# A change to a kernel

A Trainium2 kernel in raw Bass. Each change is traced through the code before it is run; then its result is given, and at the end why.

## The inputs

From the reference program:

~~~python
kernel_name = 'mk_decoder_preln_d2_seqx_r4_38a69a'
~~~

The reference program's inputs, by name, type and shape:

~~~text
x: float32 [8, 256, 256]
ctx_768: float32 [8, 256, 192]
L0_attn_Wq: float32 [4, 256, 256]
L0_attn_bq: float32 [4, 256]
L0_attn_Wk: float32 [4, 256, 256]
L0_attn_bk: float32 [4, 256]
L0_attn_Wv: float32 [4, 256, 256]
L0_attn_bv: float32 [4, 256]
L0_attn_Wo: float32 [4, 256, 256]
L0_attn_bo: float32 [4, 256]
L0_attn_W1: float32 [4, 256, 1024]
L0_attn_b1: float32 [4, 1024]
L0_attn_W2: float32 [4, 1024, 256]
L0_attn_b2: float32 [4, 256]
L0_attn_g1: float32 [4, 256]
L0_attn_be1: float32 [4, 256]
L0_attn_g2: float32 [4, 256]
L0_attn_be2: float32 [4, 256]
L0_attn_gf: float32 [256]
L0_attn_bef: float32 [256]
L0_xattn_Wv: float32 [128, 256]
L0_xattn_bv: float32 [128]
L0_xattn_Wt: float32 [128, 192]
L0_xattn_bt: float32 [128]
L0_ffn_gate_w: float32 [256, 8]
L0_ffn_w0: float32 [256, 256]
L0_ffn_b0: float32 [256]
L0_ffn_w1: float32 [256, 256]
L0_ffn_b1: float32 [256]
L1_attn_in_proj_w: float32 [1024, 256]
L1_attn_in_proj_b: float32 [1024]
L1_attn_conv_w: float32 [512, 1, 4]
L1_attn_conv_b: float32 [512]
L1_attn_x_proj_w: float32 [96, 512]
L1_attn_dt_proj_w: float32 [512, 64]
L1_attn_dt_proj_b: float32 [512]
L1_attn_out_proj_w: float32 [256, 512]
L1_attn_out_proj_b: float32 [256]
L1_attn_A_log: float32 [512, 16]
L1_attn_D: float32 [512]
L1_xattn_Wq: float32 [256, 512]
L1_xattn_Wk: float32 [192, 512]
L1_xattn_Wv: float32 [192, 512]
L1_xattn_Wo: float32 [512, 256]
L1_xattn_bo: float32 [256]
L1_ffn_Wr: float32 [256, 8]
L1_ffn_br: float32 [8]
L1_ffn_W1: float32 [8, 256, 1024]
L1_ffn_b1: float32 [8, 1024]
L1_ffn_W2: float32 [8, 1024, 256]
L1_ffn_b2: float32 [8, 256]
~~~

## The kernel

This version passes the check below. Parts that the changes do not touch are left out, as marked.

~~~python
import numpy as np
import concourse.bass as bass
from concourse import mybir
from contextlib import ExitStack
F32 = mybir.dt.float32
BF16 = mybir.dt.bfloat16
I32 = mybir.dt.int32
I16 = mybir.dt.int16
ALU = mybir.AluOpType
ACT = mybir.ActivationFunctionType
AX = mybir.AxisListType.X
P = 128
B, S, D = 8, 256, 256
N = B * S
NT = N // P
KC = D // P
PAIRS = B // 2
TT = 4
W = TT * P
# ... lines 20 to 24 left out
HX, CT, E0 = 128, 192, 8
DI, NS, DTR, KCONV = 512, 16, 64, 4
BC = 2 * NS
IC = DI // P
NG = 2
UNITS = NS // NG * IC
QH, QD = 8, 64
QI = QH * QD
QC = QI // P
NE, EF, CAP = 8, 1024, N * 2 // 8
# ... lines 35 to 41 left out
END_STEPS = 5
HEAD_STEPS, TAIL_STEPS, CROSS_STEPS = 47, 5, 22
# ... lines 44 to 52 stand in the diff
C_MID = C_SLOT + 8
C_LOWER = C_MID + 1
C_ALL = C_LOWER + NE * NE
def shape_constants():
# ... lines 57 to 68 left out
    e = np.arange(NE)
    c[:, C_LOWER:C_ALL] = (e[None, :] < e[:, None]).reshape(1, -1)
    return c
class Steps:
    def __init__(self, eng, sem):
        self.eng, self.sem, self.base, self.n = eng, sem, 0, 0
# ... lines 75 to 78 left out
    def enter(self):
        self.start = self.base + self.n
    def at(self, done):
        self.base, self.n = self.start + done, 0
    def end_loop(self, times):
        assert self.n == self.per, (self.n, self.per)
        self.base, self.n = self.start + times * self.per, 0
    def mark(self, ins):
        self.n += 1
        ins.then_inc(self.sem, 1)
        return self.base + self.n
# ... lines 90 to 93 left out
    def apart(self, ins):
        self.n += 1
        ins.then_inc(self.sem, 1)
        hold(self.eng, self.sem, self.base + self.n)
def hold(eng, sem, value):
    eng.wait_ge(sem, value)
    eng.sem_inc(HELD[0], 1)
# ... lines 101 to 135 left out
def decoder(nc, t, out):
    ctx = ExitStack()
    def sem(name):
        return ctx.enter_context(nc.semaphore(name))
    ts = bass.ts
# ... lines 141 to 144 left out
    hst = keep(NT, D)
    const = keep(C_ALL)
    stats, mv, ve, rstd = keep(TT, 6), keep(TT, 2), keep(TT), keep(TT)
    lgall = keep(NT, 8)
# ... lines 149 to 157 left out
    qkb, qkb1 = a(2 * KC), a(2 * KC)
    b1 = a(FM)
    hbuf, hT = a(TT, D), a(KC, W)
    expq = a(2 * KC, W)
# ... lines 162 to 172 left out
    EARLY = ARENA - (4 * HX + KC * E0 + KC * 2 * D + KC * 2 * DI + IC * (DTR + BC) + DI + IC * D + KC * NE
                     + 2 + 2 * IC + IC * KCONV + 3 * IC + 6 * D + NE + IC * NS)
# ... lines 175 to 179 left out
    w_r = a(KC, NE)
# ... lines 181 to 184 left out
    rows2 = a(4 * D + 2 * D + NE)
    r_gf, r_bef, r_out, r_xo = (rows2[:, i * D:(i + 1) * D] for i in range(4))
    r_pair, r_r = rows2[:, 4 * D:6 * D], rows2[:, 6 * D:6 * D + NE]
# ... lines 188 to 190 left out
    w_q, w_k, w_v, w_o = a(KC, QI), a(2, QI), a(2, QI), a(QC, D)
    uh_2, xn, xnT = a(NG, W), a(TT, D), a(KC, W)
    ctxT = a(2, W)
    STAGE = a.at
    dn = xn
    spare = hst[:, (PAIRS - 2) * TT:PAIRS * TT, :].rearrange("p t d -> p (t d)")
    tT, vT, tsq, vsq = (spare[:, i * W:(i + 1) * W] for i in range(4))
    tn = tsq
    eb = spare.rearrange("p (t d) -> p t d", t=TT)
    xr, xrT = hst[:, (PAIRS - 1) * TT:PAIRS * TT, :], xnT
    a = Arena(arena, STAGE)
    zs, xs, dt, dtx = a(IC, W), a(IC, W), a(IC, W), a(IC, W)
    dtr_bc, more = a(W), a(W)
    steps16 = [one.bitcast(I16).rearrange("p (n t) -> p n t", n=NG) for one in (dtr_bc, more)]
    dtr_bc = dtr_bc[0:DTR + BC, :]
    dtr, bc = dtr_bc[0:DTR, :], dtr_bc[DTR:DTR + BC, :]
    late = a.at
# ... lines 208 to 211 left out
    uh.append(uh_2)
    def chunks_at(at):
        return arena[:, at:at + IC * W].rearrange("p (c t) -> p c t", c=IC)
    xpad = arena[:, units_at:units_at + IC * 2 * (S + KCONV - 1)].rearrange("p (c s t) -> p c s t", c=IC, s=2)
    soft_e, soft_l, soft_d, soft_r = chunks_at(units_at), chunks_at(units_at + IC * W), dtx, chunks_at(late + 2 * NG * W)
    qT, kT, vv = a(QC, W), a(QC, W), a(TT, QI)
    mx, nm, sm = a(4, 2), a(4, 2), a(TT, QH)
    pexp, pT = [a(2, S) for _ in range(2)], [a(4, P) for _ in range(2)]
# ... lines 220 to 227 left out
    above, level = a(NT, NE, NE), a(NT, NE, NE)
    cnt, sel, top = a(NT, NE), a(NT, NE), [a(NT, NE) for _ in range(2)]
    picked, before, rank = a(NT, NE), a(NT, NE), a(NT, NE)
    lt, gate, rk, base, over, place = ([a(NT) for _ in range(2)] for _ in range(6))
# ... lines 232 to 241 left out
    rows_to = nc.dram_tensor("rows_to_experts", (NE * CAP, D), F32, kind="Internal").ap()
    bc_rows = nc.dram_tensor("bc_rows", (BC, W), F32, kind="Internal").ap()
    rows_back = nc.dram_tensor("rows_from_experts", (NE * CAP, D), F32, kind="Internal").ap()
    pa = [ctx.enter_context(nc.psum_tensor(f"pa{i}", [P, 512], F32)) for i in range(4)]
    pt = [ctx.enter_context(nc.psum_tensor(f"pt{i}", [P, 512], F32)) for i in range(2)]
    po = [ctx.enter_context(nc.psum_tensor(f"po{i}", [P, 512], F32)) for i in range(2)]
# ... lines 248 to 253 stand in the diff
    bvo_in, ln1_in, ln2_in = sem("bvo_in"), sem("ln1_in"), sem("ln2_in")
    dve_step, pool_step, act_step = sem("dve_step"), sem("pool_step"), sem("act_step")
# ... lines 256 to 260 left out
    qk_done, min_ready, exp_ready = sem("qk_done"), sem("min_ready"), sem("exp_ready")
# ... lines 262 to 270 left out
    w_cross_in = sem("w_cross_in")
    w_in_2, ctx_in, a_exp, a_ready = sem("w_in_2"), sem("ctx_in"), sem("a_exp"), sem("a_ready")
# ... lines 273 to 279 stand in the diff
    dtp_done, soft_ready, dt_ready, bc_kept = (sem(n) for n in ("dtp_done", "soft_ready", "dt_ready", "bc_kept"))
    rows_in, starts_ready = [sem(f"rows_in{j}") for j in range(2)], sem("starts_ready")
    da_ready, scan_done, hc_ready, ysum_done, yg_ready, proj_done = (
        sem(n) for n in ("da_ready", "scan_done", "hc_ready", "ysum_done", "yg_ready", "proj_done"))
    s2_done, nm_ready, pexp_ready = (sem(n) for n in ("s2_done", "nm_ready", "pexp_ready"))
    pT_done, pT_out, av2_done, at2_ready, wo2_done = (sem(n) for n in ("pT_done", "pT_out", "av2_done", "at2_ready", "wo2_done"))
    route_done, wo2_out = sem("route_done"), sem("wo2_out")
    u_ready, dtx_ready = sem("u_ready"), sem("dtx_ready")
    at2T_done, at2T_out = sem("at2T_done"), sem("at2T_out")
    xr_ready = sem("xr_ready")
    soft_e_ready, soft_u_ready, abs_ready, relu_ready = sem("soft_e_ready"), sem("soft_u_ready"), sem("abs_ready"), sem("relu_ready")
    logits_ready, sel_ready, rank_done, lt_ready, gexp_ready, places_ready = (
        sem(n) for n in ("logits_ready", "sel_ready", "rank_done", "lt_ready", "gexp_ready", "places_ready"))
# ... lines 293 to 307 left out
    def _(sp):
# ... lines 309 to 312 left out
        def layer_weights(l, first):
# ... lines 314 to 317 left out
            for tile, name in ((wq, "L0_attn_Wq"), (wk, "L0_attn_Wk"), (wv, "L0_attn_Wv")):
                sp.dma_start(tile, t[name][l].rearrange("(k p) n -> p k n", p=P)).then_inc(qkv_w_in, 16)
            after(kf_ready, KC)
            sp.dma_start(qkb, t["qk_bias"][l]).then_inc(qkv_w_in, 16)
# ... lines 322 to 340 left out
        for dst, name in ((w_sv, "sim_wv"), (w_gate, "gate"), (w_pair, "pair_w"), (w_in, "ssm_in"), (w_xp, "ssm_xp"),
                          (w_out, "ssm_out"), (w_r, "L1_ffn_Wr")):
            sp.dma_start(dst, t[name].rearrange("(k p) n -> p k n", p=P)).then_inc(w_in_2, 16)
        sp.dma_start(w_st[:, 0, :], t["sim_wt"][0:P, :]).then_inc(w_in_2, 16)
        sp.dma_start(w_st[DTR:P, 1, :], t["sim_wt"][P:CT, :]).then_inc(w_in_2, 16)
        for dst, name in ((w_dt, "ssm_dt"), (cols, "cols"), (acol, "a_log")):
            sp.dma_start(dst, t[name]).then_inc(w_in_2, 16)
# ... lines 348 to 351 left out
        for dst, name in ((w_q, "L1_xattn_Wq"), (w_o, "L1_xattn_Wo")):
            sp.dma_start(dst, t[name].rearrange("(k p) n -> p k n", p=P)).then_inc(w_cross_in, 16)
        for dst, name in ((w_k, "L1_xattn_Wk"), (w_v, "L1_xattn_Wv")):
            sp.dma_start(dst[:, 0, :], t[name][0:P, :]).then_inc(w_cross_in, 16)
            sp.dma_start(dst[0:CT - P, 1, :], t[name][P:CT, :]).then_inc(w_cross_in, 16)
        def context(p, first, more, done):
            sp.dma_start(first, t["ctxT"][0:P, ts(p, W)]).then_inc(done, 16)
            sp.dma_start(more, t["ctxT"][P:CT, ts(p, W)]).then_inc(done, 16)
        def spread_rows(p):
# ... lines 361 to 366 left out
            for g in range(NS // NG):
# ... lines 368 to 371 left out
                for first, tile in ((0, Bs[g % 2]), (NS, Cs[g % 2])):
# ... lines 373 to 379 stand in the diff
            if p < PAIRS - 1:
# ... lines 381 to 399 left out
        for e in range(2, NE):
# ... lines 401 to 403 left out
        for e in range(NE - 2, NE):
# ... lines 405 to 410 left out
    def _(pool):
        step = Steps(pool, pool_step)
        def deviations(n, c, k):
            hold(pool, var_ready, n)
# ... lines 415 to 417 left out
        hold(pool, const_in, 16)
# ... lines 419 to 421 left out
        nc.gpsimd.tensor_copy(hbuf, hst[:, 0:TT, :]).then_inc(hbuf_ready, 1)
# ... lines 423 to 427 left out
        def layer(n, attn, ffn, end, after):
            m = n - 1
            if attn:
                la, p = attn
            if after is not None:
                hold(pool, h_ready, 2 * n + 4)
                hold(pool, ht_done, 2 * n + 2)
                nc.gpsimd.tensor_copy(hbuf, hst[:, ts(after, TT), :]).then_inc(hbuf_ready, 1)
            if ffn:
                groups = 4 * m if end is None else 4 * m + end
                step.at(groups)
                lf = ffn[0]
                for s in range(2):
# ... lines 441 to 446 stand in the diff
            if attn:
# ... lines 448 to 454 stand in the diff
                    deviations(PAIRS + groups + 2 + s + 1, 2 * s, 2)
# ... lines 456 to 459 left out
        pool.sem_inc(xf_kept, 1)
        step.enter()
        def send_rows(first, end, places):
# ... lines 463 to 465 left out
            for i in range(first, end):
                for k in range(2):
                    nc.gpsimd.indirect_dma_start(
                        out=rows_to, out_offset=bass.IndirectOffsetOnAxis(ap=into[k][:, i:i + 1], axis=0), in_=hst[:, i, :], in_offset=None,
                        bounds_check=NE * CAP - 1, oob_is_err=False).then_inc(scattered, 16)
        def mixer(p, q, n):
# ... lines 472 to 483 left out
            if q is not None:
                deviations(GROUPS + groups + more + 1, 0, TT)
                hold(pool, xr_ready, q + 1)
                if p is None:
                    pool.sem_inc(xf_kept, 1)
                else:
                    nc.gpsimd.tensor_copy(hst[:, ts(q, TT), :], xr).then_inc(xf_kept, 1)
            if n is not None:
                hold(pool, dt_ready, 2 * n + 2)
# ... lines 493 to 496 left out
        for k in range(2):
            for j in range(2):
                pool.wait_ge(ye_kept[j], 16 * (NE // 2 - 1 + (1 - j if k == 0 else 1)))
            pool.wait_ge(order_ready, 2)
            rows = CAP * (NE - 1 + k)
# ... lines 502 to 507 left out
    def _(act):
        def layer(n, attn, ffn, end, after):
            m = n - 1
            def evacuate(k, dst, src):
                act.wait_ge(tr_done, 4 * n + k + 1)
                nc.scalar.copy(dst, src).then_inc(tr_out, 1)
            def input_evacuated(n, k):
                act.wait_ge(ht_done, 2 * n + k + 1)
                nc.scalar.copy(hT[:, k, :], po[k][:, :]).then_inc(ht_out, 1)
            def exponentials(first, end):
                for j in range(first, end):
                    act.wait_ge(min_ready, 4 * n + j + 1)
                    nc.scalar.activation(expq[:, j, :], expq[:, j, :], ACT.Exp).then_inc(exp_ready, 1)
            if not ffn:
# ... lines 522 to 525 left out
            if ffn:
                for s in range(2):
                    act.wait_ge(ytr_done, 2 * m + s + 1)
                    nc.scalar.copy(yT[:, :, s * S:(s + 1) * S], pt[s][:, :].rearrange("p (k t) -> p k t", k=KC)).then_inc(ytr_out, 1)
            if attn:
                exponentials(KC, 2 * KC)
            if ffn:
                act.wait_ge(w1_in, 32 * ffn[0] + 32)
            for half in range(2):
                if ffn:
                    for i in range(FM // 2 * half, FM // 2 * (half + 1)):
                        act.wait_ge(up_done, FM * m + i + 1)
                        nc.scalar.activation(gT[:, i, :], pa[(i + 2) % 4][:, :], ACT.Gelu, bias=b1[:, i:i + 1]).then_inc(gelu_ready, 1)
# ... lines 539 to 541 left out
            def weighed(tile):
                act.wait_ge(av_done, 4 * n + tile + 1)
                nc.scalar.copy(num[tile % 2], po[tile % 2][:, :].rearrange("p (b q) -> p b q", b=H // HB)).then_inc(num_out, 1)
# ... lines 545 to 562 left out
        step = Steps(act, act_step)
# ... lines 564 to 569 left out
        def mixer(p, q, n):
            heads, tails, ends = begun(p, q)
            def part(u):
                act.wait_ge(head_done, len(HEAD) * n + u + 1)
                return (bank_head if p is not None else late_banks[u % 4])[:, :]
# ... lines 575 to 580 left out
            def rows_out(u, s):
                nc.scalar.copy(xnT[:, :, s * S:(s + 1) * S], part(u).rearrange("p (k t) -> p k t", k=KC)).then_inc(head_a, 1)
# ... lines 583 to 616 left out
            def x_half(c):
                act.wait_ge(in_done, 8 * n + c + 1)
                a_(xpad[:, c, :, 3:3 + S], x_banks[c][:, :].rearrange("p (s t) -> p s t", s=2), ACT.Identity,
                   bias=in_b[:, c:c + 1]).then_inc(in_out, 1)
            def z_half(c):
                act.wait_ge(in_done, 8 * n + IC + c + 1)
                a_(zs[:, c, :], z_banks[c][:, :], ACT.Silu, bias=in_b[:, IC + c:IC + c + 1]).then_inc(in_out, 1)
# ... lines 624 to 632 stand in the diff
            def past_start(tile):
                return tile.rearrange("p n (s t) -> p (n s) t", s=2)[:, :, 1:]
            def decay_exp(i, p):
                g, c = i // IC, i % IC
                if i < IC:
                    act.wait_ge(dt_ready, 2 * p + 1 + i // 2)
                if i >= len(dA):
                    act.wait_ge(scan_done, UNITS * p + i - len(dA) + 1)
                for n in range(NG):
                    last = a_(past_start(dA[i % len(dA)])[:, 2 * n:2 * n + 2, :], dt[:, c, :].rearrange("p (s t) -> p s t", s=2)[:, :, 1:],
                              ACT.Exp, scale=acol[:, c, NG * g + n:NG * g + n + 1])
                return step.mark(last)
            def decay_steps(i, exped, p):
                step.passed(exped)
                if i == 0:
                    act.wait_ge(bc_kept, 16 * p + 16)
                if i >= 2:
                    act.wait_ge(da_ready, UNITS * p + i - 1)
                return step.mark(a_(past_start(steps16[i % 2]), past_start(dA[i % len(dA)]), ACT.Relu, scale=-DECAY_STEPS, bias=const[:, C_MID:C_MID + 1]))
            def decay_value(i, stepped):
                step.passed(stepped)
                a_(past_start(dA[i % len(dA)]), past_start(steps16[i % 2]), ACT.Copy, scale=-1.0 / DECAY_STEPS, bias=DECAY_TOP).then_inc(da_ready, 1)
            def cross(i):
                if i % 2 == 0 and 1 <= i // 2 <= 16:
# ... lines 657 to 660 left out
                        act.wait_ge(pT_done, 16 * q + u - 1)
                    for b in range(2):
# ... lines 663 to 668 stand in the diff
                    if u >= 2:
                        act.wait_ge(av2_done, 16 * q + u - 1)
                    nc.scalar.copy(pT[u % 2], bank_tr[:, :].rearrange("p (b i) -> p b i", b=4)).then_inc(pT_out, 1)
                if i % 8 == 3 and i >= 11:
                    act.wait_ge(at2T_done, 4 * q + (i - 11) // 8 + 1)
# ... lines 674 to 684 stand in the diff
                        cross(i)
                    if n is not None:
# ... lines 687 to 712 left out
            if n is not None:
# ... lines 714 to 720 left out
                nc.scalar.copy(dtr_bc, xp_bank[0:DTR + BC, :]).then_inc(xp_out, 1)
                z_half(1)
                for c in range(IC):
                    act.wait_ge(dtp_done, IC * n + c + 1)
                    a_(soft_e[:, c, :], dt_banks[c][:, :], ACT.Abs, bias=dt_b[:, c:c + 1]).then_inc(abs_ready, 1)
                act.wait_ge(abs_ready, IC * n + IC)
                halves = [slice(0, IC // 2), slice(IC // 2, IC)]
                for half in halves:
# ... lines 729 to 753 stand in the diff
            for j in range(2):
                for s in range(2):
                    act.wait_ge(tr3_done, 4 * q + 2 * j + s + 1)
                    nc.scalar.copy(xgT[:, :, s * S:(s + 1) * S], pt[s][:, :].rearrange("p (k t) -> p k t", k=KC)).then_inc(tr3_out, 1)
                act.wait_ge(we_in[j], 64 * q + 64)
                for m in range(EF // P):
                    act.wait_ge(up3_done, 16 * q + 8 * j + m + 1)
                    a_(gTe[:, m, :], pa[m % 4][:, :], ACT.Gelu, bias=b1e[j][:, m:m + 1]).then_inc(gelu3_ready, 1)
    @block.vector
    def _(dve):
        step = Steps(dve, dve_step)
        v = nc.vector
        def normalise(n, c, src, dst):
# ... lines 767 to 773 left out
            for i, one in enumerate(src):
                last = v.tensor_scalar(dst[i], one, mv[:, c + i, 0:1], rstd[:, c + i:c + i + 1], ALU.subtract, ALU.mult)
# ... lines 776 to 780 left out
        def first_rows(p):
            step.at(p)
            at = [bass.ds(p * TT + i, 1) for i in range(TT)]
            normalise(p + 1, 0, [xst[:, j, :].rearrange("p a d -> p (a d)") for j in at],
                      [hst[:, j, :].rearrange("p a d -> p (a d)") for j in at]).then_inc(h_ready, 2)
# ... lines 786 to 793 left out
        def layer(n, attn, ffn, end, after):
            m = n - 1
            ended = 0 if end is None else end
            step.at(n * ATTN_STEPS + m * FFN_STEPS + ended * END_STEPS if ffn else 0)
# ... lines 798 to 804 left out
            def scaled(group, s, rows, dst, gamma):
                dve.wait_ge(rstd_ready, PAIRS + 4 * m + ended + group + 1)
                for i in (2 * s, 2 * s + 1):
# ... lines 808 to 813 stand in the diff
                dve.wait_ge(h_ready, 2 * PAIRS + 2 * m)
                for s in range(2):
                    dve.wait_ge(wo_done, 2 * m + s + 1)
                    v.tensor_tensor(two(r1, s), pa[s][:, :].rearrange("p (t d) -> p t d", t=2), two(xb, s), ALU.add)\
                        .then_inc(r1_ready, 1)
                for s in range(2):
# ... lines 820 to 825 stand in the diff
            if attn:
# ... lines 827 to 836 stand in the diff
                        .then_inc(qf_ready if j < KC else kf_ready, 1)
# ... lines 838 to 841 left out
                for s in range(2):
                    dve.wait_ge(v_done, 2 * n + s + 1)
                    for i in range(2):
                        last = v.tensor_tensor(vaug[:, 2 * s + i, :, 0:HD],
                                               po[s][:, ts(i, D)].rearrange("p (h e) -> p h e", h=H),
                                               vecs[:, V_BV, :].rearrange("p (h e) -> p h e", h=H), ALU.add)
                    last.then_inc(vaug_ready, 1)
                for i in range(2 * KC):
                    dve.wait_ge(kv_done, 4 * n + i + 1)
                    v.tensor_tensor(kvm[:, i // KC, i % KC, :], pa[(i + 2) % 4][:, 0:KC * P], head_mask, ALU.mult)\
                        .then_inc(kvm_ready, 1)
            def mask_scores(tile):
                if tile >= 2:
                    dve.wait_ge(av_done, 4 * n + tile - 1)
                for g in range(4):
                    i = 4 * tile + g
                    dve.wait_ge(sc_done, 16 * n + i + 1)
                    v.tensor_tensor(scm[:, i % 8, :, :], pa[g][:, :].rearrange("p (h q) -> p h q", h=4),
                                    tri.unsqueeze(1).broadcast_to([P, 4, P]), ALU.mult).then_inc(scm_ready, 1)
            def divide(tile):
                dve.wait_ge(numT_done, 4 * n + tile + 1)
                num = pt[tile % 2][:, :].rearrange("p (h e) -> p h e", h=H)
# ... lines 864 to 867 left out
            def ffn_residual(s):
                dve.wait_ge(down_done, 2 * m + s + 1)
                dve.wait_ge(yb_ready, 2 * m + s + 1)
                v.tensor_tensor(two(r1, s), po[s][:, :].rearrange("p (t d) -> p t d", t=2), two(yb, s), ALU.add).then_inc(down_out, 1)
                dve.wait_ge(down_out, 2 * m + s + 1)
                statistics(s, r1)
            def ffn_normalised(s):
                scaled(2 + s, s, r1, r1, V_G2)
                v.tensor_tensor(hst[:, bass.ds(pf * TT + 2 * s, 2), :], two(r1, s), row(V_BE2, 2), ALU.add).then_inc(h_ready, 1)
            if attn:
                mask_scores(0)
            if ffn:
                ffn_residual(0)
            if attn:
                mask_scores(1)
            if ffn:
                ffn_residual(1)
            if attn:
                mask_scores(2)
                divide(0)
            if ffn:
                ffn_normalised(0)
            if attn:
                mask_scores(3)
                divide(1)
            if ffn:
                ffn_normalised(1)
            if attn:
                divide(2)
                divide(3)
            if end is not None:
                dve.wait_ge(w_in_2, W2_IN)
                hold(dve, h_ready, 2 * PAIRS + 2 * m + 2)
                rows_of = [hst[:, bass.ds(end * TT + i, 1), :].rearrange("p a d -> p (a d)") for i in range(TT)]
                pair = hst[:, ts(end, TT), :]
# ... lines 903 to 989 left out
        def mixer(p, q, n):
# ... lines 991 to 996 left out
            def wide(r, n):
                return r.unsqueeze(1).broadcast_to([P, n, r.shape[1]])
# ... lines 999 to 1049 left out
            def head(i):
                if i == 0:
                    statistics(rows_of(n))
                if i == 1:
                    if p is not None:
                        dve.wait_ge(tail_tr, p)
# ... lines 1056 to 1129 left out
            def convolved(c):
                dve.wait_ge(in_out, 8 * n + c + 1)
                dst = xs[:, c, :].rearrange("p (s t) -> p s t", s=2)
# ... lines 1133 to 1142 left out
            def step_sizes():
# ... lines 1144 to 1151 left out
                dve.wait_ge(relu_ready, IC * n + IC)
# ... lines 1153 to 1173 left out
            if p is not None:
                for c in range(IC):
                    dve.wait_ge(ysum_done, UNITS * p + UNITS - IC + c + 1)
                    step.after(v.scalar_tensor_tensor(dtx[:, c, :], xs[:, c, :], skip[:, c:c + 1], pa[c][:, :], ALU.mult, ALU.add))
# ... lines 1178 to 1184 left out
            if p is not None:
# ... lines 1186 to 1191 left out
                v.tensor_tensor(pair, pair, wide(r_out, TT), ALU.add).then_inc(xc_ready, 1)
                hold(dve, xc_ready, p + 1)
                statistics(rows)
            if q is not None:
                cross(UNITS + 3)
                dve.wait_ge(wo2_out, 4 * q + 4)
                step.apart(v.tensor_tensor(xst[:, ts(q, TT), :], xst[:, ts(q, TT), :], wide(r_xo, TT), ALU.add))
            if p is not None:
                if q is not None:
                    dve.wait_ge(tail_tr, p)
# ... lines 1202 to 1204 left out
            if n is not None:
                for c in range(IC):
                    dve.wait_ge(abs_ready, IC * n + c + 1)
                    v.tensor_scalar(dt[:, c, :], dt_banks[c][:, :], dt_b[:, c:c + 1], 0.0, ALU.add, ALU.max).then_inc(relu_ready, 1)
            if q is not None:
                scaled(cross_group + 1, rows_of(q), [xr[:, i, :] for i in range(TT)]).then_inc(xr_ready, 1)
            if n is not None:
# ... lines 1212 to 1218 stand in the diff
            assert step.n == want, (step.n, want)
        ssm_and_cross(dve, mixer)
# ... lines 1221 to 1227 left out
        def experts_out(q, first):
            for j in range(2):
# ... lines 1230 to 1232 left out
                for s in range(2):
                    dve.wait_ge(down3_done[j], 2 * q + s + 1)
                    v.tensor_tensor(two(ye[j], s), po[s][:, :].rearrange("p (t d) -> p t d", t=2),
                                    b2e[j].unsqueeze(1).broadcast_to([P, 2, D]), ALU.add).then_inc(ye_ready[j], 1)
        experts_out(0, True)
        with dve.Fori(1, NE // 2) as q:
# ... lines 1239 to 1249 left out
    def _(pe):
        mm = nc.tensor.matmul
        def transposed(dst, src):
            return nc.tensor.transpose(dst, src, ident)
        pe.wait_ge(const_in, 16)
        def layer(n, attn, ffn, end, after):
            m = n - 1
            def scores(tile):
                for e in range(4):
                    for g in range(4):
# ... lines 1260 to 1263 left out
                        last = mm(pa[g][:, ts(e, P)], keys, qf[ts(g, 32), c, ts(tile, P)], start=True, stop=True)
                        if e == 3:
                            last.then_inc(sc_done, 1)
            def weigh(tile):
                if tile >= 2:
                    pe.wait_ge(num_out, 4 * n + tile - 1)
                elif ffn:
                    pe.wait_ge(down_out, 2 * m + tile + 1)
                s, bank = tile // 2, po[tile % 2]
                for b in range(H // HB):
                    c, half = b // 2, b % 2
                    if tile % 2:
                        mm(bank[:, ts(b, P)], kvm[:, s, c, ts(half, P)], qf[:, c, ts(tile, P)], start=True, stop=True)
                    for j in range(HB):
# ... lines 1278 to 1281 left out
                        last = mm(bank[ts(j, VA), ts(b, P)], vaug[:, tile, h, :], scm[:, (4 * tile + g) % 8, e, :],
# ... lines 1283 to 1327 left out
            def values(s):
                for i in range(2):
                    for k in range(KC):
                        last = mm(po[s][:, ts(i, D)], hT[:, k, ts(2 * s + i, P)], wv[:, k, :], start=k == 0, stop=k == KC - 1)
                last.then_inc(v_done, 1)
# ... lines 1333 to 1338 left out
            if attn:
# ... lines 1340 to 1343 left out
                pe.wait_ge(qkv_w_in, 64 * la + 64)
                pe.wait_ge(ht_out, 2 * n + 2)
                for j in range(2 * KC):
# ... lines 1347 to 1352 left out
                    last.then_inc(qk_done, 1)
# ... lines 1354 to 1414 left out
        def ranks(first, end, ready):
# ... lines 1416 to 1418 left out
            mm(pa[1][:, at], ones, flat_sel[:, at], start=True, stop=True).then_inc(rank_done, 1)
        def mixer(p, q, n):
            heads, tails, ends = begun(p, q)
            late_base = LATE * tails + LATE_X * ends
# ... lines 1423 to 1430 left out
            def text():
# ... lines 1432 to 1434 left out
                mm(bank, w_st[DTR:P, 1, :], ctxN_more, start=False, stop=True).then_inc(head_done, 1)
            def text_norm():
                bank = part(1)
                pe.wait_ge(head_a, HEAD_A * n + 1)
                mm(bank, ones, tsq, start=True, stop=True).then_inc(head_done, 1)
# ... lines 1440 to 1452 left out
            def visual_norm():
                bank = part(5)
                pe.wait_ge(head_a, HEAD_A * n + 5)
                for i in range(TT):
                    last = mm(bank[:, i:i + 1], vsq[:, ts(i, P)], ones[:, 0:1], start=True, stop=True)
                last.then_inc(head_done, 1)
            def dots(s):
                bank = part(6 + s)
                pe.wait_ge(head_a, HEAD_A * n + 5)
                for i in range(2):
                    last = mm(bank[:, ts(i, S)], vT[:, ts(2 * s + i, P)], tT[:, s * S:(s + 1) * S], start=True, stop=True)
                last.then_inc(head_done, 1)
            def gates():
                bank = part(10)
                pe.wait_ge(head_a, HEAD_A * n + 8)
                for i in range(TT):
                    for c in range(KC):
                        last = mm(bank[:, ts(i, E0)], xnT[:, c, ts(i, P)], w_gate[:, c, :], start=c == 0, stop=c == KC - 1)
                last.then_inc(head_done, 1)
            def expert_pair(i):
                bank = part(11 + i)
                for c in range(KC):
                    last = mm(bank, xnT[:, c, ts(i, P)], w_pair[:, c, :], start=c == 0, stop=c == KC - 1)
                last.then_inc(head_done, 1)
            def in_half(m, bank):
                for c in range(KC):
                    last = mm(bank[:, :], w_in[:, c, ts(m, P)], xnT[:, c, :], start=c == 0, stop=c == KC - 1)
# ... lines 1480 to 1505 left out
            def state_sum(i):
                g, c = i // IC, i % IC
                pe.wait_ge(hc_ready, UNITS * p + i + 1)
                for n in range(NG):
                    last = mm(pa[c][:, :], ident, uh[i % len(uh)][:, n, :], start=g == 0 and n == 0, stop=g == NS // NG - 1 and n == NG - 1)
                last.then_inc(ysum_done, 1)
            def scores2(u):
# ... lines 1513 to 1517 left out
                for b in range(2):
                    last = mm(bank_score[:, b * S:(b + 1) * S], qT[ts(e, QD), 2 * j + b, ts(tile, P)],
                              kT[ts(e, QD), 2 * j + b, (tile // 2) * S:(tile // 2 + 1) * S], start=True, stop=True)
                last.then_inc(s2_done, 1)
            def weights_transposed(u):
                pe.wait_ge(pexp_ready, 16 * q + u + 1)
                if u:
# ... lines 1525 to 1530 stand in the diff
                last.then_inc(pT_done, 1)
# ... lines 1532 to 1537 stand in the diff
                    for k in range(2):
# ... lines 1539 to 1556 stand in the diff
                for c in range(KC):
                    for i in range(2):
                        last = transposed(bank[:, ts(2 * c + i, P)], xn[:, 2 * s + i, ts(c, P)])
# ... lines 1560 to 1566 stand in the diff
            def cross_scores(i):
                if i % 2 == 0 and i // 2 < 16:
                    scores2(i // 2)
            def cross(i):
                if i % 2 == 1 and i // 2 < 16:
# ... lines 1572 to 1577 stand in the diff
                    pe.wait_ge(pT_out, 16 * q + min(4 * tile + 5, 16))
                    for c in range(QC):
                        last = transposed(bank_tr[:, ts(c, P)], at2[:, ts(c, P)])
                    last.then_inc(at2T_done, 1)
                if i % 8 == 3 and i >= 11:
# ... lines 1583 to 1585 left out
                    for c in range(QC):
                        last = mm(bank_score[:, 0:D], at2T[:, c, :], w_o[:, c, :], start=c == 0, stop=c == QC - 1)
                    last.then_inc(wo2_done, 1)
            if p is not None:
                pe.wait_ge(soft_e_ready, 2 * p + 2)
                pe.wait_ge(relu_ready, IC * p + IC)
# ... lines 1592 to 1610 left out
            if p is not None:
# ... lines 1612 to 1614 left out
                for s in range(2):
                    for i in range(2):
                        for c in range(IC):
                            last = mm(proj_banks[s][:, ts(i, D)], dtx[:, c, ts(2 * s + i, P)], w_out[:, c, :], start=c == 0, stop=c == IC - 1)
# ... lines 1619 to 1621 left out
            if n is not None:
# ... lines 1623 to 1625 left out
                for c in range(IC):
                    pe.wait_ge(xs_ready, IC * n + c + 1)
                    last = mm(xp_bank[0:DTR + BC, :], w_xp[:, c, :], xs[:, c, :], start=c == 0, stop=c == IC - 1)
# ... lines 1629 to 1632 left out
                for c in range(IC):
# ... lines 1634 to 1639 left out
                    mm(dt_banks[c][:, :], w_dt[:, ts(c, P)], dtr, start=True, stop=True).then_inc(dtp_done, 1)
            if p is not None:
                pe.wait_ge(proj_added, 2 * p + 2)
            if q is not None:
                pe.wait_ge(wo2_out, 4 * q + 4)
# ... lines 1645 to 1650 stand in the diff
                for m in range(4):
                    if n is not None and m >= 2:
                        pe.wait_ge(in_out, 8 * n + 5 + m)
                    keys(m)
# ... lines 1655 to 1685 stand in the diff
            for j in range(2):
                pe.wait_ge(xg_in[j], 16 * q + 16)
                for s in range(2):
                    if j:
                        pe.wait_ge(tr3_out, 4 * q + s + 1)
                    for c in range(KC):
                        for i in range(2):
                            last = transposed(pt[s][:, ts(2 * c + i, P)], xg[j][:, 2 * s + i, ts(c, P)])
# ... lines 1694 to 1696 left out
                for m in range(EF // P):
                    if m >= 4:
                        pe.wait_ge(gelu3_ready, 16 * q + 8 * j + m - 3)
                    for c in range(KC):
                        last = mm(pa[m % 4][:, :], w1e[j][:, c, ts(m, P)], xgT[:, c, :], start=c == 0, stop=c == KC - 1)
# ... lines 1702 to 1704 left out
                for s in range(2):
                    for i in range(2):
                        for m in range(EF // P):
                            if s == 0 and i == 0:
                                pe.wait_ge(gelu3_ready, 16 * q + 8 * j + m + 1)
                            last = mm(po[s][:, ts(i, D)], gTe[:, m, ts(2 * s + i, P)], w2e[j][:, m, :], start=m == 0, stop=m == EF // P - 1)
                    last.then_inc(down3_done[j], 1)
        experts(0, True)
        with pe.Fori(1, NE // 2) as q:
            experts(q, False)
    ctx.close()
def host_arrays(inputs):
# ... lines 1717 to 1727 left out
    arrays["b1e_cols"] = f["L1_ffn_b1"].reshape(NE, EF // P, P).transpose(0, 2, 1)
# ... lines 1729 to 1733 left out
    arrays |= {
        "ctxT": f["ctx_768"].reshape(N, CT).T,
# ... lines 1736 to 1760 left out
~~~

## The check

Each version is built for the chip and then run in the instruction-level simulator with its race detector on. The run must end, and the outputs must be finite and agree with the reference within bounds. A version can fail by a data race, a semaphore race, a deadlock, NaN or inf, wrong values, a read of memory that it has not written, or a refusal by the build. The simulator fills memory that was never written with NaN and refuses most reads of bytes that still belong to an earlier tile.

## Change 1, to the kernel above

~~~diff
--- before.py
+++ after.py
@@ -44,9 +44,10 @@
 ACT_STEPS = 2 * UNITS
 CROSS_SLOTS = 36
 ROUTED_EARLY = 43
+VALUE_COPIES = (0, 1, 6, 8)
 HEAD = "AAAAAAVVAAVVVVVAA"
 HEAD_A, HEAD_V = HEAD.count("A"), HEAD.count("V")
-LATE, LATE_X = 14, 2
+LATE, LATE_X = 10, 2
 C_ID, C_TRI, C_STRICT, C_ONES, C_BD = 0, 128, 256, 384, 512
 C_EVEN = C_BD + KC * P
 C_ODD, C_MHALF, C_SLOT = C_EVEN + 1, C_EVEN + 2, C_EVEN + 6
@@ -248,6 +249,7 @@
     bank_head, bank_score, bank_tr, bank_av = pt[0], pt[1], po[0], po[1]
     x_banks, z_banks = (pt[0], pa[0], pa[1], pa[2]), (pa[0], pa[2], pt[0], pt[1])
     proj_banks, xp_bank = (pa[3], pt[0]), pa[1]
+    value_banks, route_banks, route_bank = (po[1], po[1], po[0], po[0]), (pa[2], pa[3]), pa[2]
     dt_banks, late_banks = (pa[3], pa[0], pa[1], pa[2]), (po[0], po[1], pt[0], pt[1])
     const_in, x_in = sem("const_in"), [sem(f"x_in{p}") for p in range(PAIRS)]
     qkv_w_in, wo_in, w1_in, w2_in = sem("qkv_w_in"), sem("wo_in"), sem("w1_in"), sem("w2_in")
@@ -273,7 +275,8 @@
     xn_ready, xc_ready, xf_kept = sem("xn_ready"), sem("xc_ready"), sem("xf_kept")
     ctxn_in, head_done, head_a, head_v = sem("ctxn_in"), sem("head_done"), sem("head_a"), sem("head_v")
     ge_ready, sil_ready = sem("ge_ready"), sem("sil_ready")
-    late_done, late_out, tail_tr, kv_used = sem("late_done"), sem("late_out"), sem("tail_tr"), sem("kv_used")
+    late_done, late_out, tail_tr = sem("late_done"), sem("late_out"), sem("tail_tr")
+    v2_done, v2_out = sem("v2_done"), sem("v2_out")
     proj_added = sem("proj_added")
     in_done, in_out, conv_ready, xs_ready, xp_done, xp_out = (
         sem(n) for n in ("in_done", "in_out", "conv_ready", "xs_ready", "xp_done", "xp_out"))
@@ -373,7 +376,7 @@
                     sp.dma_start(tile, bc_rows[first + g * NG:first + g * NG + NG, :].partition_broadcast(P)).then_inc(rows_in[g % 2], 16)
                 if g == 2:
                     if p:
-                        sp.wait_ge(kv_used, p)
+                        sp.wait_ge(v2_done, TT * p)
                     context(p, ctxT[:, 0, :], ctxT[0:CT - P, 1, :], ctx_in)
         context(0, ctxN, ctxN_more, ctxn_in)
         for p in range(PAIRS):
@@ -441,6 +444,8 @@
                     deviations(PAIRS + groups + s + 1, 2 * s, 2)
             if ffn:
                 hold(pool, ln2_in, 16 * lf + 16)
+                if attn:
+                    hold(pool, min_ready, 4 * n + 2)
                 for s in range(2):
                     hold(pool, y_ready, 2 * m + s + 1)
                     nc.gpsimd.tensor_tensor(two(yb, s), two(y, s), row(V_B2, 2), ALU.add).then_inc(yb_ready, 1)
@@ -448,7 +453,6 @@
                 hold(pool, bvo_in, 16 * la + 16)
                 if ffn:
                     hold(pool, r1_ready, 2 * m + 2)
-                    hold(pool, min_ready, 4 * n + 1)
                 nc.gpsimd.tensor_tensor(xb, hst[:, ts(p, TT), :], row(V_BO, TT), ALU.add).then_inc(xb_ready, 1)
             if ffn:
                 for s in range(2):
@@ -624,9 +628,9 @@
             def conv_silu(c):
                 act.wait_ge(conv_ready, IC * n + c + 1)
                 a_(xs[:, c, :], xs[:, c, :], ACT.Silu).then_inc(xs_ready, 1)
-            def late(k, dst, bank=None):
+            def late(k, dst, bank):
                 act.wait_ge(late_done, LATE * tails + LATE_X * ends + k + 1)
-                bank = (late_banks[k % 4] if bank is None else bank)[:, :]
+                bank = bank[:, :]
                 if len(dst.shape) == 3:
                     bank = bank.rearrange("p (k t) -> p k t", k=KC)
                 nc.scalar.copy(dst, bank).then_inc(late_out, 1)
@@ -663,6 +667,10 @@
                         last = a_(pexp[u % 2][:, b, :], bank_score[:, b * S:(b + 1) * S], ACT.Exp, bias=nm[:, u % 4, b:b + 1], scale=SCALE,
                                   accum_out=sm[:, tile, h0 + 2 * b:h0 + 2 * b + 1])
                     last.then_inc(pexp_ready, 1)
+                if i in VALUE_COPIES:
+                    m = VALUE_COPIES.index(i)
+                    act.wait_ge(v2_done, TT * q + m + 1)
+                    nc.scalar.copy(vv[:, m, :], value_banks[m][:, :]).then_inc(v2_out, 1)
                 if i % 2 == 1 and 0 <= (i - 3) // 2 < 16:
                     u = (i - 3) // 2
                     act.wait_ge(pT_done, 16 * q + u + 1)
@@ -674,11 +682,11 @@
                     nc.scalar.copy(at2T, bank_tr[:, :].rearrange("p (k t) -> p k t", k=QC)).then_inc(at2T_out, 1)
             if p is not None:
                 step.at(ACT_STEPS * p + 2)
-                stepped = step.base
                 for i in range(UNITS):
                     if i + 1 < UNITS:
                         exped = decay_exp(i + 1, p)
-                    decay_value(i, stepped)
+                    if i:
+                        decay_value(i, stepped)
                     if i + 1 < UNITS:
                         stepped = decay_steps(i + 1, exped, p)
                     if q is not None:
@@ -729,25 +737,25 @@
                     a_(soft_e[:, half], soft_e[:, half], ACT.Exp, scale=-1.0).then_inc(soft_e_ready, 1)
                 z_half(2)
                 z_half(3)
+            if q is not None:
+                for s in range(2):
+                    late(s, xrT[:, :, s * S:(s + 1) * S], route_banks[s])
+            if n is not None:
                 for k, half in enumerate(halves):
                     act.wait_ge(soft_u_ready, 2 * n + k + 1)
                     a_(soft_l[:, half], soft_d[:, half], ACT.Ln).then_inc(soft_ready, 1)
+            routed = LATE_X if q is not None else 0
             if p is not None:
                 for k in range(4):
-                    late(k, kT[:, k, :])
-                for s in range(2):
-                    late(4 + s, xnT[:, :, s * S:(s + 1) * S])
-                for k in range(4):
-                    late(6 + k, qT[:, k, :])
+                    late(routed + k, kT[:, k, :], late_banks[k])
+                for s in range(2):
+                    late(routed + 4 + s, xnT[:, :, s * S:(s + 1) * S], late_banks[s])
             if n is not None:
                 step.at(ACT_STEPS * n)
-                decay_steps(0, decay_exp(0, n), n)
+                decay_value(0, decay_steps(0, decay_exp(0, n), n))
             if p is not None:
                 for k in range(4):
-                    late(10 + k, vv[:, k, :])
-            if q is not None:
-                for s in range(2):
-                    late((LATE if p is not None else 0) + s, xrT[:, :, s * S:(s + 1) * S], pt[s])
+                    late(routed + 6 + k, qT[:, k, :], late_banks[(6 + k) % 4])
         ssm_and_cross(act, mixer)
         top_gates(NT - TT, NT, 2)
         with act.Fori(0, NE // 2) as q:
@@ -808,6 +816,9 @@
                     last = v.tensor_scalar(dst[:, i, :], rows[:, i, :], mv[:, i, 0:1], rstd[:, i:i + 1], ALU.subtract, ALU.mult)
                 step.after(last)
                 step.after(v.tensor_tensor(two(dst, s), two(dst, s), row(gamma, 2), ALU.mult))
+            def capped(j):
+                dve.wait_ge(qk_done, 4 * n + j + 1)
+                v.tensor_scalar(expq[:, j, :], pa[(j + 2) % 4][:, :], qkb[:, j:j + 1], 0.0, ALU.add, ALU.min).then_inc(min_ready, 1)
             if ffn:
                 lf, pf = ffn
                 dve.wait_ge(xb_ready, m + 1)
@@ -820,6 +831,9 @@
                     dve.wait_ge(r1_ready, 2 * m + s + 1)
                     statistics(s, r1)
                 dve.wait_ge(ln1_in, 16 * lf + 16)
+                if attn:
+                    dve.wait_ge(qkv_w_in, 64 * attn[0] + 64)
+                    capped(0)
                 for s in range(2):
                     scaled(s, s, r1, y, V_G1)
                     v.tensor_tensor(two(y, s), two(y, s), row(V_BE1, 2), ALU.add).then_inc(y_ready, 1)
@@ -827,10 +841,11 @@
                 la = attn[0]
                 dve.wait_ge(qkv_w_in, 64 * la + 64)
                 step.after(v.tensor_scalar(qkb1, qkb, 1.0, None, ALU.add))
+                if not ffn:
+                    capped(0)
                 for j in range(2 * KC):
-                    dve.wait_ge(qk_done, 4 * n + j + 1)
-                    v.tensor_scalar(expq[:, j, :], pa[(j + 2) % 4][:, :], qkb[:, j:j + 1], 0.0, ALU.add, ALU.min).then_inc(min_ready, 1)
-                for j in range(2 * KC):
+                    if j + 1 < 2 * KC:
+                        capped(j + 1)
                     dve.wait_ge(exp_ready, 4 * n + j + 1)
                     dst = (qf if j < KC else kf)[:, j % KC, :]
                     v.scalar_tensor_tensor(dst, pa[(j + 2) % 4][:, :], qkb1[:, j:j + 1], expq[:, j, :], ALU.add, ALU.max)\
@@ -1212,7 +1227,7 @@
                 step_sizes()
             if q is not None:
                 dve.wait_ge(route_done, q + 1)
-                v.tensor_tensor(lgall[:, ts(q, TT), :], po[0][:, 0:TT * NE].rearrange("p (t e) -> p t e", t=TT), wide(r_r, TT), ALU.add)\
+                v.tensor_tensor(lgall[:, ts(q, TT), :], route_bank[:, 0:TT * NE].rearrange("p (t e) -> p t e", t=TT), wide(r_r, TT), ALU.add)\
                     .then_inc(logits_ready, 1)
             want = (HEAD_STEPS if n is not None else 0) + (TAIL_STEPS if p is not None else 0) + (CROSS_STEPS if q is not None else 0)
             want += ROUTED_EARLY if p is None and n is None else 0
@@ -1525,6 +1540,8 @@
                     pe.wait_ge(pT_out, 16 * q + u)
                 if u >= 5 and u % 4 == 1:
                     pe.wait_ge(at2T_out, 4 * q + u // 4)
+                if u in (2, 3):
+                    pe.wait_ge(v2_out, TT * q + u + 1)
                 for b in range(2):
                     for k in range(2):
                         last = transposed(bank_tr[:, ts(2 * b + k, P)], pexp[u % 2][:, b, ts(k, P)])
@@ -1532,6 +1549,8 @@
             def weigh2(u):
                 tile, h0 = u // 4, 4 * (u % 4 // 2) + u % 2
                 pe.wait_ge(pT_out, 16 * q + u + 1)
+                if u == 0:
+                    pe.wait_ge(v2_out, TT * q + 2)
                 if u % 4 == 0 and tile:
                     pe.wait_ge(at2_ready, 4 * q + tile)
                 for b in range(2):
@@ -1539,18 +1558,21 @@
                         last = mm(bank_av[:, ts(h0 + 2 * b, QD)], pT[u % 2][:, 2 * b + k, :],
                                   vv[:, 2 * (tile // 2) + k, ts(h0 + 2 * b, QD)], start=k == 0, stop=k == 1)
                 last.then_inc(av2_done, 1)
+            routed = LATE_X if q is not None else 0
             def late_bank(k):
                 if k >= 4:
-                    pe.wait_ge(late_out, late_base + k - 3)
+                    pe.wait_ge(late_out, late_base + routed + k - 3)
                 return late_banks[k % 4][:, :]
             def keys(m):
                 bank = late_bank(m)
                 mm(bank, w_k[:, 0, ts(m, P)], ctxT[:, 0, :], start=True, stop=False)
                 mm(bank, w_k[0:CT - P, 1, ts(m, P)], ctxT[0:CT - P, 1, :], start=False, stop=True).then_inc(late_done, 1)
             def values(m):
-                bank = late_bank(10 + m)
+                bank = value_banks[m][:, :]
+                if m == 1:
+                    pe.wait_ge(v2_out, TT * q + 1)
                 mm(bank, ctxT[:, 0, ts(m, P)], w_v[:, 0, :], start=True, stop=False)
-                mm(bank, ctxT[0:CT - P, 1, ts(m, P)], w_v[0:CT - P, 1, :], start=False, stop=True).then_inc(late_done, 1)
+                mm(bank, ctxT[0:CT - P, 1, ts(m, P)], w_v[0:CT - P, 1, :], start=False, stop=True).then_inc(v2_done, 1)
             def tail_transposed(s):
                 bank = late_bank(4 + s)
                 pe.wait_ge(xn_ready, 3 * heads + tails + (3 if n is not None else 0) + 1)
@@ -1560,7 +1582,7 @@
                 last.then_inc(late_done, 1)
             def queries(m):
                 bank = late_bank(6 + m)
-                pe.wait_ge(late_out, late_base + 6)
+                pe.wait_ge(late_out, late_base + routed + 6)
                 for c in range(KC):
                     last = mm(bank, w_q[:, c, ts(m, P)], xnT[:, c, :], start=c == 0, stop=c == KC - 1)
                 last.then_inc(late_done, 1)
@@ -1572,6 +1594,8 @@
                     weights_transposed(i // 2)
                 if i % 2 == 0 and 1 <= i // 2 <= 16:
                     weigh2(i // 2 - 1)
+                if i in (0, 1, 4, 6):
+                    values((0, 1, 4, 6).index(i))
                 if i % 8 == 2 and i >= 10:
                     tile = i // 8 - 1
                     pe.wait_ge(at2_ready, 4 * q + tile + 1)
@@ -1645,6 +1669,16 @@
             if n is not None:
                 in_half(IC + 2, z_banks[2])
                 in_half(IC + 3, z_banks[3])
+            if q is not None:
+                pe.wait_ge(xr_ready, q + 1)
+                if n is not None:
+                    pe.wait_ge(abs_ready, IC * n + IC)
+                    pe.wait_ge(relu_ready, IC * n + IC)
+                for s in range(2):
+                    for c in range(KC):
+                        for i in range(2):
+                            last = transposed(route_banks[s][:, ts(2 * c + i, P)], xr[:, 2 * s + i, ts(c, P)])
+                    last.then_inc(late_done, 1)
             if p is not None:
                 pe.wait_ge(w_cross_in, CROSS_W_IN)
                 pe.wait_ge(ctx_in, 32 * p + 32)
@@ -1655,31 +1689,21 @@
                 for s in range(2):
                     tail_transposed(s)
                 pe.sem_inc(tail_tr, 1)
+            if q is not None:
+                pe.wait_ge(late_out, late_base + routed)
+                for i in range(TT):
+                    for c in range(KC):
+                        last = mm(route_bank[:, ts(i, NE)], xrT[:, c, ts(i, P)], w_r[:, c, :], start=c == 0, stop=c == KC - 1)
+                last.then_inc(route_done, 1)
+            if p is not None:
                 for m in range(4):
                     queries(m)
-                for m in range(4):
-                    values(m)
-                pe.sem_inc(kv_used, 1)
-            if q is not None:
-                pe.wait_ge(xr_ready, q + 1)
-                if p is not None:
-                    pe.wait_ge(late_out, late_base + 12)
-                for s in range(2):
-                    for c in range(KC):
-                        for i in range(2):
-                            last = transposed(pt[s][:, ts(2 * c + i, P)], xr[:, 2 * s + i, ts(c, P)])
-                    last.then_inc(late_done, 1)
-                pe.wait_ge(late_out, late_base + (LATE if p is not None else 0) + 2)
-                for i in range(TT):
-                    for c in range(KC):
-                        last = mm(po[0][:, ts(i, NE)], xrT[:, c, ts(i, P)], w_r[:, c, :], start=c == 0, stop=c == KC - 1)
-                last.then_inc(route_done, 1)
-                if p is not None:
+                if q is not None:
                     pe.wait_ge(logits_ready, q + 1)
             if n is not None:
                 pe.wait_ge(in_out, 8 * n + 8)
             if p is not None:
-                pe.wait_ge(late_out, late_base + LATE)
+                pe.wait_ge(late_out, late_base + routed + LATE)
         ssm_and_cross(pe, mixer)
         ranks(NT - TT, NT, 2)
         def experts(q, first):
~~~

### Trace

1. The diff, hunk by hunk:
   - Constants: `VALUE_COPIES` is added, and `LATE` goes 14 to 10.
   - Banks: `value_banks` = po[1], po[1], po[0], po[0]; `route_banks` = pa[2], pa[3]; `route_bank` = pa[2].
   - Semaphores: `kv_used` goes, `v2_done` and `v2_out` come.
   - SP: the context reload waits on `v2_done`.
   - Pool: the `min_ready` hold moves from xb to yb, with value 4n+2.
   - ACT: `late` takes its bank explicitly; value copies sit in `cross`; `decay_value(0)` moves to the previous mixer's end; the xrT copies move ahead of the key copies.
   - DVE: `capped(j)` runs one ahead of the kernel-feature step; the logits are read from pa[2].
   - PE: value matmuls move into `cross`; route transposes come before the keys; the route matmul comes after the tail transposes and before the queries.

2. Context reload. SP waits `v2_done` at TT*p before loading pair p. In a mixer with q = p-1, the four `values` calls raise it to 4q+4 = 4p. For p=1 that is 4, reached at PE slot 6, so the old ctxT has been read. Group 2 serves units 8 to 11, and slot 6 comes before those. The count closes this.

3. Value banks.
   - Slot 0 writes po[1]. Slot 1 waits `v2_out` at 4q+1 before rewriting it. Slot 2, `weigh2(0)`, waits 4q+2 before using po[1] as bank_av.
   - Slot 4: `weigh2(1)` waits `pT_out` at 16q+2, so transpose 1 has left po[0]; then `values(2)` writes po[0].
   - Slot 5: `weights_transposed(2)` waits 4q+3, given by ACT at i=6 after pexp 2, which that same transpose already needs.
   - Slot 6: `weigh2(2)` waits `pT_out` 16q+3, then `values(3)` writes po[0]. Slot 7 waits 4q+4, given by ACT at i=8.
   - No cycle shows: ACT's pT copy of u=2 is at i=7, after the m=2 copy at i=6.
   - Chunks 2 and 3 of vv are first read by tile 2, u=8, well after slot 7.

4. Could vv be overwritten while an earlier pair still reads it? ACT's copy waits on a `v2_done` that PE raises after the previous pair's `weigh2(15)`. The Trainium skill's TensorE page states that MATMULs complete in program order, so those reads are over.

5. Layer hunk. Does `capped(0)` before y stall? It needs `qk_done` 4n+1, and the bias load is covered by `qkv_w_in` 64*la+64. PE's layer order is partly left out, so that point is not fully visible; ACT, though, takes the ytr copies before `exponentials(KC, ...)`. Pool's 4n+2 hold needs `capped(1)`, which DVE reaches without waiting on yb; `yb_ready` is first needed in `ffn_residual`. On the printed lines Pool and DVE do not block each other.

6. The decay move. `decay_value(0, decay_steps(0, ...))` passes the marked step before reading steps16, and raises `da_ready` to 32n+1 early. The loop skips i=0 with `if i:` and starts at `step.at(ACT_STEPS * p + 2)`, two marks already made. Counts agree.

7. Late counts in a mixer with p and q: `late_base`, then 2 route transposes, 4 keys, 2 tail transposes, 4 queries, 12 in all. ACT copies in the same order with k = 0, 1, 2..5, 6, 7, 8..11. LATE + LATE_X = 12, so the bases agree. The final wait `late_base + routed + LATE` is 12 as well.

8. Route banks. Before writing pa[2] and pa[3], PE waits `abs_ready` and `relu_ready` in full, so both readers of dt_banks are done. pa[3] as a projection bank is covered by the earlier `proj_added` wait. The route matmul's rewrite of pa[2] follows `late_out` at late_base+2. The read by DVE is covered by `route_done`, and PE's later `logits_ready` wait precedes the next state sums in pa[2].

9. Which SBUF bytes do those copies fill? The declaration reads `xr, xrT = hst[:, (PAIRS - 1) * TT:PAIRS * TT, :], xnT`, so xrT and xnT are one buffer. Writing xrT early is safe against `in_half`, since PE issued those reads before the transposes whose completion raises `late_done`.

10. The same buffer has a second writer: ACT's `late(routed + 4 + s, xnT[:, :, s * S:(s + 1) * S], late_banks[s])`, for the tail of p. PE's order with p=1, q=0 is: route transposes, keys, `tail_transposed(0)`, `tail_transposed(1)`, `sem_inc(tail_tr)`, then `pe.wait_ge(late_out, late_base + routed)` and eight matmuls reading `xrT[:, c, ts(i, P)]`, then the queries.
    - The question is what holds ACT's xnT copies until those eight reads end.
    - `late(routed + 4, ...)` waits `late_done` at base+7, raised by `tail_transposed(0)`; `late(routed + 5, ...)` waits base+8, raised by `tail_transposed(1)`. Both are earlier on PE than the route matmuls.
    - ACT's preceding work is the four kT copies and, with n, the Ln activations. None waits on `route_done`, which only DVE's logits line awaits.

11. Does PE's own wait close it? `late_out` at late_base+2 says only that the two xrT copies have landed; it sets no upper bound. ACT can pass base+7 and write columns 0 to 255 while PE is still in `tail_transposed(1)`, before the first route matmul. The queries wait late_base+8 for the tail copies, which orders the queries but not the route reads. The removed arrangement put the xrT copies after the queries, so this overlap of lifetimes is new.

12. Could an indirect chain order them? ACT's tail copy would have to follow something that follows `route_done`: the logits. DVE makes xn ready before `tail_transposed`, and PE's `logits_ready` wait is after the queries. No printed line links them. The overlap occurs in each mixer with both p and q.

13. Weighing. The banks, the late counts, the value path and the decay move hold on the printed lines. The fault is ACT writing xnT for the tail of p while PE reads the same bytes as xrT for the routing of q, with no wait between. If the copy lands first, the router logits would also be wrong, but the race detector meets the unordered pair first. The forecast is a data race in SBUF on xnT/xrT.

Verdict before the run: it fails with a data race (chance of passing: 6 in 100).

### Result

The version deadlocked.

~~~text
DeadlockException: Deadlock detected!
simulate(): machine quiescent with 14 timeline(s) still parked — deadlock:
  Core 0: ACT waits for PE, PE waits for ACT.
  The program has branches, so an instruction said to be still to come may never run.
  Core 0: ACT is stuck at I-2228 (TensorCopy, kernel.py:673): v2_done (Sem170) is 1 and must be >= 2. PE I-10704 (Matmult, kernel.py:1575) adds 1 on each pass of its loop, and PE is stuck in that loop at I-10726; 11 more instructions would add to it.
  Core 0: PE is stuck at I-10726 (Matmult, kernel.py:1268): pexp_ready (Sem194) is 0 and must be >= 1. ACT I-2250 (Activation, kernel.py:667) would add 1, but comes 11 instructions after I-2228, where ACT is stuck; 47 more instructions would add to it.
  Core 0: DVE is stuck at I-6209 (EventSemaphore, just before kernel.py:1136): da_ready (Sem186) is 34 and must be >= 35. ACT I-2215 (Activation, kernel.py:658) adds 1 on each pass of its loop, and ACT is stuck in that loop at I-2228; 62 m
~~~

## Trying a fix

ACT's copy with m=1 (q=0) waits for v2_done 2 in cross(1). The second value matmul, values(1), stands after weights_transposed(0) in PE's cross(1), and PE waits there for pexp_ready 1. ACT issues that exponential in its cross(2), behind the copy: a cycle. DVE's wait for da_ready 35 is a consequence, ACT having issued two values of pair 1; the message is cut in DVE's entry. The placement of `values` in slot 1 set it off. values(1) must precede weights_transposed(0); po[1] is free once v2_out is 1, which ACT's first copy gives. Moving the PE call leaves ACT's order alone. Separately, steps 9 to 12 hold: xrT and xnT share bytes, so the route matmuls must precede the tail transposes whose late_done releases ACT's overwrite.

~~~diff
--- before.py
+++ after.py
@@ -1591,10 +1591,12 @@
                     scores2(i // 2)
             def cross(i):
+                if i == 1:
+                    values(1)
                 if i % 2 == 1 and i // 2 < 16:
                     weights_transposed(i // 2)
                 if i % 2 == 0 and 1 <= i // 2 <= 16:
                     weigh2(i // 2 - 1)
-                if i in (0, 1, 4, 6):
-                    values((0, 1, 4, 6).index(i))
+                if i in (0, 4, 6):
+                    values(i // 2)
                 if i % 8 == 2 and i >= 10:
                     tile = i // 8 - 1
@@ -1687,7 +1689,4 @@
                         pe.wait_ge(in_out, 8 * n + 5 + m)
                     keys(m)
-                for s in range(2):
-                    tail_transposed(s)
-                pe.sem_inc(tail_tr, 1)
             if q is not None:
                 pe.wait_ge(late_out, late_base + routed)
@@ -1697,4 +1696,7 @@
                 last.then_inc(route_done, 1)
             if p is not None:
+                for s in range(2):
+                    tail_transposed(s)
+                pe.sem_inc(tail_tr, 1)
                 for m in range(4):
                     queries(m)
~~~

PE reached weights_transposed(0) in the failed run, and ACT had passed its first copy, so values(1) can run there and release ACT. Slots 4 and 6 keep their calls. ACT's xnT copies now follow late_done increments issued behind the route matmuls. Late counts do not change. The remaining risk is a fault later in the loop with both p and q, or in left-out bank users, which the deadlock hid. Chance of passing: 83 in 100.

The patched version passed the check.

The run confirms that the version now completes with correct values and no race found; it was not run on a chip. The patch cures the deadlock by placing `values(1)` ahead of the wait that closed the cycle. The patch was not run without the route hunk, so the run does not prove that the overlap would have been reported. That hunk gives up running the tail transposes ahead of the wait for the xrT copies. The value copies and early routing stay.

## Why change 1 failed

By the code and the message, one engine's waits are met in program order, so a cycle across two engines never clears. Before the change all value matmuls of a pair preceded the unit loop that reads them. For the shared buffer, its last read must precede the write that replaces it; formerly the xrT copies followed the queries.

A chip would hang too: by the Trainium skill, "PSUM — Partial Sum Buffer", ScalarE's queue is strict FIFO and matmuls start in program order.

The trace in hindsight. Step 3 went wrong. Its sentence "Slot 1 waits `v2_out` at 4q+1 before rewriting it" is true, but its later "No cycle shows" is false: it never ran the call that stands first in PE's slot 1. `if i % 2 == 1 and i // 2 < 16:` is true at i=1. The cycle checks covered only later slots.

Step 13 is false too where it says that the value path holds, and its forecast of a data race did not come true: the run stops inside the unit loop of the first mixer that has both p and q, before that mixer's late copies. Its ranking of the race ahead of wrong logits was not tested.

The xnT/xrT overlap of steps 9 to 12 is real on the printed lines, but no run reported it. The patched version removes it by issuing the route matmuls before `tail_transposed(0)`, whose `late_done` releases ACT's first write.

To carry over. When a producer and its evacuating copy are interleaved into numbered slots on two engines, list every wait of each shared slot in program order on both engines, and check that no wait ahead of the producer needs something the other engine issues only after its own wait for that producer.
